# A change to a kernel

A Trainium2 kernel in raw Bass. Each change is traced through the code before it is run; then its result is given, and at the end why.

## The inputs

The reference program's inputs, by name, type and shape:

~~~text
x: float32 [6250, 256]
src: int32 [200000]
dst: int32 [200000]
L0_gnn_Wv: float32 [256, 256]
L0_gnn_bv: float32 [256]
L0_gnn_wq: float32 [256]
L0_gnn_bq: float32 []
L0_gnn_wk: float32 [256]
L0_gnn_bk: float32 []
L1_gnn_W1: float32 [256, 256]
L1_gnn_W2: float32 [256, 256]
L1_gnn_b: float32 [256]
~~~

## The kernel

This version passes the check below. Parts that the changes do not touch are left out, as marked.

~~~python
import concourse.bass as bass
from concourse import mybir
from contextlib import ExitStack
N, D, E = 6250, 256, 200000
P = 125
# ... lines 6 to 11 stand in the diff
ONE, QC, RS = D, D + 1, D
EC = E // P
G = 5
NG, GB = N // G, P // G
WG = 256
GC = 5
NC = GB // GC
KEYS = G * NB
FG = 5
# ... lines 21 to 26 left out
HC = 500
NODST = 7000.0
UP = 1
MAGIC = 12582912.0
def gnn(nc, x, src, dst, Wv, bv, wq, bq, wk, bk, W1, W2, b1, out):
# ... lines 32 to 42 left out
    tab1 = nc.dram_tensor("tab1", (N, TW), f32).ap()
    x1d = nc.dram_tensor("x1d", (N, D), f32).ap()
    ctx = ExitStack()
    with ctx:
# ... lines 47 to 103 left out
        mv = sb("mv", [P, NB, 2])
        rstd = sb("rstd", [P, NB])
        nmr = sb("nmr", [P, NB])
        rstd1 = sb("rstd1", [P, NB])
        nmr1 = sb("nmr1", [P, NB])
# ... lines 109 to 112 left out
        rso = sb("rso", [P, NB])
        filled = sb("filled", [P, NB])
        stats = sb("stats", [P, NB, 6])
        hn = [sb(f"hn{h}", [P, D]) for h in range(2)]
        hT = [sb(f"hT{h}", [128, 4, P]) for h in range(2)]
        trow = [sb(f"trow{h}", [P, TW]) for h in range(2)]
        junk = sb("junk", [P, D])
        xt = [sb(f"xt{h}", [P, D]) for h in range(2)]
        x1t = [sb(f"x1t{h}", [P, D]) for h in range(2)]
        U, F = x1t, hn
# ... lines 123 to 126 left out
        sf = sb("sf", [P, 6])
# ... lines 128 to 141 left out
        XH = NB // 2
# ... lines 143 to 156 left out
        assert NB * D + 3 * EC <= 2 * ROWS
# ... lines 158 to 161 left out
        split = piece(0, NB * 3 * D // 2, bf16).rearrange("p (t c) -> p t c", c=3 * D)
        CW = P * NB // 2
        counts = [piece(NB * 3 * D // 2 + h * CW, CW, bf16).rearrange("p (s u) -> p u s", u=NB) for h in range(2)]
        assert NB * 3 * D // 2 + 2 * CW <= 2 * ROWS + 2 * WTS
        f_in = [count[:, h * 2 * FG * D:(h + 1) * 2 * FG * D].bitcast(f32).rearrange("p (t d) -> p t d", d=D)
                for h in range(2)] if 4 * FG * D <= P * NB else None
        rest = dT[:, 0:2 * FG * D // 2 * 2].bitcast(f32).rearrange("p (t d) -> p t d", d=D)
        ps_q = pb("ps_q", [128, 512])
        ps_k = pb("ps_k", [128, 512])
        ps_m = pb("ps_m", [128, 512])
        ps_h = pb("ps_h", [128, 512])
        ps_a = [pb(f"ps_a{h}", [128, 512]) for h in range(2)]
        ps_t = pb("ps_t", [128, 4, 128])
        ps_o = pb("ps_o", [128, 512])
        ps_key = [ps[:].rearrange("p (c n) -> p c n", n=128)[:, :, 0:P] for ps in (ps_k, ps_h)]
        ps_ct = [ps_t[:].rearrange("p a b -> p (a b)")[0:P, 0:2 * KEYS], ps_o[0:P, 0:2 * KEYS]]
# ... lines 178 to 183 stand in the diff
            edge_in0 edge_in1 ndl_made0 ndl_made1 sq_made0 sq_made1 got00 got01 got10 got11
            used00 used01 used10 used11 half_max qT_made m3_made ke_made me_made ohT_made dst16_out zero_out dT_in acc_in0 acc_in1 acc_out0 acc_out1 acc_made0 acc_made1 lw_made w_read k3_made dve_f
            e_made0 e_made1 w_made00 w_made01 w_made10 w_made11 corr_in corr_made
            oh_made hist_ps hist_made x_in_l0 x_in_l1 x1_made0 x1_made1 std1_in std1_made
            scaled1 f_made0 f_made1 f_out0 f_out1 x1_out0 x1_out1 deg_made sod_made rs_made rs_out
            eq_made x1_in0 x1_in1 f2_made0 f2_made1 up_made upT_made upT_copied o_ps o_read ss_made norm_made
            y_out0 y_out1 y_made0 y_made1 settled dve_c pool_c fin_used""".split()
        S = {n: sem(n) for n in names}
        counters = """used00 used01 used10 used11 ndl_made0 ndl_made1 x1_made0 x1_made1 f_made0 f_made1
            hist_ps hist_made y_made0 y_made1 upT_made upT_copied o_read hT_made h_row
            w_made00 w_made01 w_made10 w_made11 acc_made0 acc_made1 me_made ring_full d_sum0 d_sum1 ring_used ct_copied
            up_made up_made c_made c_made b_made fin_used fin_used ring_used ring_used ct_copied deg_part deg_part""".split()
        stores = "x1_out0 x1_out1 f_out0 f_out1 y_out0 y_out1 pre_tab acc_out0 acc_out1 ct_out0 ct_out1".split()
        def flat(t):
            return t.rearrange("p a b -> p (a b)")
        def over_tiles(col, n, w):
            return col.unsqueeze(1).to_broadcast([col.shape[0], n, w])
        def over_slots(col, n, w):
            return col.unsqueeze(2).to_broadcast([col.shape[0], n, w])
        def v_bank(h, c, u):
            return (h + c + u) % 2
        def settle(eng):
            eng.sem_inc(S["settled"], 1)
# ... lines 207 to 211 left out
        def _(sp):
# ... lines 213 to 233 left out
            sp.dma_start(st_row[:, 0:NG], startd.unsqueeze(0)).then_inc(S["start_in"], 16)
# ... lines 235 to 237 left out
            with sp.Fori(0, XH) as p:
                for h in range(2):
                    sp.wait_ge(S["h_row"], UP + 2 * p + h + 1)
                    sp.dma_start(tab0[bass.ds((2 * p + h) * P, P), :], trow[h][:]).then_inc(S["pre_tab"], 16)
            sp.wait_ge(S["windows_out"], 16)
            R, RD, RG, G1 = rounds(sp)
# ... lines 244 to 247 left out
            def window(r, b, k, h, c):
                e0 = sp.value_load(wind[0:1, bass.ds(r * NB + b, 1)], min_val=0, max_val=E)
                sp.wait_ge(S[f"w_made{h}{c}"], UP + k)
                sp.dma_start(edge[h][:], edges[bass.ds(e0, WIN), :].rearrange("(p e) c -> p e c", p=128)) \
                    .then_inc(S[f"edge_in{h}"], 16)
                return e0
            def sums_so_far(b, k, h):
                sp.wait_ge(S[f"acc_made{h}"], UP + k)
                settle(sp)
                sp.wait_ge(S[f"acc_out{h}"], 16 + 16 * k)
                sp.dma_start(acc_old[h][:], accd[bass.ds(b * P, P), :]).then_inc(S[f"acc_in{h}"], 16)
            with sp.Fori(0, R) as r:
                with sp.Fori(0, XH) as p:
                    k = r * XH + p
                    for h in range(2):
                        e0 = window(r, 2 * p + h, k, h, 0)
                        sp.wait_ge(S["me_made"], UP + 2 * k + h)
                        sp.dma_start(dT[:], dst16[bass.ds(e0, WIN)].unsqueeze(0).to_broadcast([P, WIN])) \
                            .then_inc(S["dT_in"], 16)
                        sp.wait_ge(S[f"x1_made{h}"], UP + k)
                        sp.dma_start(xt[h][:], x[bass.ds((2 * p + h) * P, P), :]).then_inc(S[f"x_in_l{h}"], 16)
                        sums_so_far(2 * p + h, k, h)
            KR = R * XH
# ... lines 271 to 289 stand in the diff
                with sp.Fori(0, XH) as p:
                    for h in range(2):
                        sp.wait_ge(S[f"d_sum{h}"], UP + p)
                        sp.dma_start(counts[h].rearrange("p u s -> p s u").rearrange("p s u -> p (s u)"),
                                     countd[bass.ds(2 * p + h, 1), :, :].rearrange("a p c -> p (a c)")) \
                            .then_inc(S[f"ct_in{h}"], 16)
                        sp.wait_ge(S[f"y_made{h}"], UP + p)
                        sp.dma_start(xt[h][:], x1d[bass.ds((2 * p + h) * P, P), :]).then_inc(S[f"x1_in{h}"], 16)
            with sp.If(G1 > 0):
                for h in range(2):
# ... lines 300 to 306 stand in the diff
            with sp.If(G1 > 0), sp.Fori(0, RG) as r:
                with sp.Fori(0, XH) as p:
                    k = r * XH + p + KR
                    for h in range(2):
                        window(r, 2 * p + h, k, h, 1)
                        sp.wait_ge(S[f"y_made{h}"], UP + r * XH + p)
                        sp.dma_start(xt[h][:], x1d[bass.ds((2 * p + h) * P, P), :]).then_inc(S[f"x1_in{h}"], 16)
                        sums_so_far(2 * p + h, k, h)
            for h in range(2):
                sp.wait_ge(S[f"y_out{h}"], 16 + (RD + RG) * XH * 16)
                sp.wait_ge(S[f"acc_out{h}"], 16 + (R + RG) * XH * 16)
            settle(sp)
        @block.gpsimd
        def _(pool):
            nc.gpsimd.iota(slot_i[:], [[1, 128]], base=0, channel_multiplier=0).then_inc(S["iotas"], 1)
            nc.gpsimd.iota(part_i[:], [[0, 1]], base=0, channel_multiplier=1).then_inc(S["iotas"], 1)
            nc.gpsimd.iota(base_i[:], [[P, NB]], base=0, channel_multiplier=0).then_inc(S["iotas"], 1)
            nc.gpsimd.iota(rstep_i[:], [[WIN, RMAX + 1]], base=0, channel_multiplier=0).then_inc(S["iotas"], 1)
# ... lines 325 to 335 left out
            for h in range(2):
                nc.gpsimd.memset(trow[h][:, D:TW], 0.0).then_inc(S["pool_c"], 1)
                pool.wait_ge(S["pool_c"], h + 1)
                nc.gpsimd.memset(trow[h][:, ONE:ONE + 1], 1.0).then_inc(S["iotas"], 1)
# ... lines 340 to 351 left out
            nc.gpsimd.tensor_scalar(tmp_hi, srcs, 0.5, 1.0 / P, ALU.add, ALU.mult).then_inc(S["pool_c"], 1)
# ... lines 353 to 376 left out
            R, RD, RG, G1 = rounds(pool)
            def gather(r, table, k0):
                with pool.Fori(0, XH) as p:
                    k = k0 + p
                    for h in range(2):
                        pool.wait_ge(S[f"edge_in{h}"], 16 * (k + 1))
                        for c in range(2):
                            pool.wait_ge(S[f"used{h}{c}"], UP + k)
                            settle(pool)
                            for t in range(c * TC, (c + 1) * TC):
# ... lines 387 to 390 left out
            with pool.Fori(0, R) as r:
                gather(r, tab0, r * XH)
            with pool.If(G1 > 0), pool.Fori(0, RG) as r:
                pool.wait_ge(S["rs_out"], 16)
                gather(r, tab1, r * XH + R * XH)
        @block.vector
        def _(dve):
# ... lines 398 to 404 left out
            own(V.tensor_copy(pairs[:, :, 1:2].bitcast(f32), dsts.unsqueeze(2)))
            V.tensor_copy(spl_s[:], pairs[:, 0:EC:SPL, 1:2].bitcast(f32).rearrange("p e c -> p (e c)")).then_inc(S["split_made"], 1)
            V.tensor_copy(pairs[:, :, 0:1], srcs.unsqueeze(2)).then_inc(S["pairs_made"], 1)
# ... lines 408 to 414 left out
            own(V.tensor_scalar(base_s[:], base[:], SCALE, None, ALU.mult))
# ... lines 416 to 420 left out
            own(V.tensor_scalar(gneg[:], thc[:], -float(NB), None, ALU.mult))
            for h in range(2):
                dve.wait_ge(S[f"x_in{h}"], 16)
                for t in range(XH):
                    last = V.bn_stats(stats[:, h * XH + t, :], xs[h][:, t, :])
                own(last)
            for t in range(NB):
                last = V.bn_aggr(mv[:, t, :], stats[:, t, :])
            own(last)
            own(V.tensor_scalar(nmr[:].unsqueeze(2), mv[:, :, 1:2], 1e-5, None, ALU.add))
            V.tensor_scalar(nmr[:], nmr[:], 1.0, None, ALU.mult).then_inc(S["pre_std"], 1)
            dve.wait_ge(S["pre_rstd"], 1)
            own(V.reciprocal(rstd[:], rstd[:]))
            own(V.tensor_tensor(nmr[:].unsqueeze(2), mv[:, :, 0:1], rstd[:].unsqueeze(2), ALU.mult))
            V.tensor_scalar(nmr[:], nmr[:], -1.0, None, ALU.mult).then_inc(S["pre_scaled"], 1)
            dve.wait_ge(S["lohi"], 1)
            V.scalar_tensor_tensor(out=key_pairs[:, :, 1:2], in0=dsts.unsqueeze(2), scalar=float(NB),
                                   in1=tmp_hi.unsqueeze(2), op0=ALU.mult, op1=ALU.add).then_inc(S["lohi"], 1)
            own(V.scalar_tensor_tensor(out=key_pairs[:, :, 0:1], in0=tmp_hi.unsqueeze(2), scalar=-float(P),
                                       in1=srcs.unsqueeze(2), op0=ALU.mult, op1=ALU.add))
# ... lines 441 to 443 left out
            own(V.tensor_scalar(gs[:, 1, :], gs[:, 0, :], float(SPL), None, ALU.mult))
# ... lines 445 to 458 left out
            own(V.tensor_tensor(gap[:], st_row[:, GB:NG + 1:GB], st_row[:, 0:NG:GB], ALU.subtract))
# ... lines 460 to 463 left out
            own(V.tensor_tensor(steps_row, st_row[:, 1:NG + 1], st_row[:, 0:NG], ALU.subtract))
# ... lines 465 to 467 left out
            own(V.tensor_tensor(flags[:, 1:2], flags[:, 5:6], flags[:, 6:7], ALU.mult))
            own(V.tensor_scalar(flags[:, 3:4], flags[:, 1:2], -1.0, 1.0, ALU.mult, ALU.add))
            own(V.tensor_tensor(flags[:, 2:3], flags[:, 0:1], flags[:, 3:4], ALU.mult))
# ... lines 471 to 475 left out
            with dve.Fori(0, XH) as p:
                for h in range(2):
# ... lines 478 to 483 left out
                    own(V.tensor_tensor(trow[h][:, 0:D], ps_a[h][0:P, 0:D], bv_s[:], ALU.add))
                    own(V.tensor_tensor_reduce(out=junk[:], in0=trow[h][:, 0:D], in1=wq_s[:], scale=1.0, scalar=0.0,
                                               op0=ALU.mult, op1=ALU.add, accum_out=sm[:, 0:1]))
                    own(V.tensor_tensor_reduce(out=junk[:], in0=trow[h][:, 0:D], in1=wk_s[:], scale=1.0, scalar=0.0,
                                               op0=ALU.mult, op1=ALU.add, accum_out=sm[:, 1:2]))
                    V.tensor_scalar(trow[h][:, QC:QC + 1], sm[:, 0:1], bqk[:, 0:1], None, ALU.add).then_inc(S["h_row"], 1)
                    own(V.tensor_scalar(kcol[:, bass.ds(t, 1)], sm[:, 1:2], bqk[:, 1:2], None, ALU.add))
                    assert made[0] == n_own
# ... lines 492 to 494 left out
            own(V.tensor_tensor(k_rest[:], kcol[:], k3[:, :, 0], ALU.subtract))
            own(V.tensor_copy(k3[:, :, 1], k_rest[:]))
            own(V.tensor_tensor(k_rest[:], k_rest[:], k3[:, :, 1], ALU.subtract))
            V.tensor_copy(k3[:, :, 2], k_rest[:]).then_inc(S["k3_made"], 1)
            for j in range(NG // P):
# ... lines 500 to 503 left out
                own(V.tensor_scalar(xt[h][:].unsqueeze(2), wedge[h][:, :, 1:2], gneg[:, j:j + 1], -1.0, ALU.add, ALU.max))
                own(V.tensor_scalar(xt[h][:], xt[h][:], float(KEYS), None, ALU.min))
# ... lines 506 to 508 left out
            R, RD, RG, G1 = rounds(dve)
            start += NB * n_own + 4 + 2 * (NG // P)
            n_own, n_fin = 47, 7
            dve.wait_ge(S["keys_made"], NG // P)
            finished = [0, 0]
            def own_f(ins):
                finished[0] += 1
                ins.then_inc(S["dve_f"], 1)
                dve.wait_ge(S["dve_f"], finished[1] + finished[0])
            def near(b, k, h):
                dve.wait_ge(S[f"edge_in{h}"], 16 * (k + 1))
                V.tensor_scalar(ndl[h][:].unsqueeze(2), edge[h][:, :, 1:2].bitcast(f32), -SCALE,
                                base_s[:, bass.ds(b, 1)], ALU.mult, ALU.add).then_inc(S[f"ndl_made{h}"], 1)
            def look_up(b, k, h):
                dve.wait_ge(S["dT_in"], 16 * (2 * k + h + 1))
                V.tensor_scalar(dT[:].bitcast(bf16), dT[:], node[:, bass.ds(b, 1)], None, ALU.is_equal) \
                    .then_inc(S["ohT_made"], 1)
            def one_hots(i, b, c):
                n, at0 = NC * i + c, SLOTS[c] * GC * 2
                dve.wait_ge(S["ring_used"], n + (2, 2, -1, 1, 1)[c])
                V.tensor_tensor(oh_low[:, at0 * P:(at0 + 2 * GC) * P].rearrange("p (g a s) -> p g a s", a=2, s=P),
                                slot_b[:, 0:P].unsqueeze(1).unsqueeze(1).to_broadcast([128, GC, 2, P]),
                                keys[:, 0:2, bass.ds(b * GB + c * GC, GC)].rearrange("p a g -> p g a").unsqueeze(3)
# ... lines 532 to 538 left out
            def weigh(b, k, h, behind):
                i, col = 2 * k + h, bass.ds(b, 1)
# ... lines 541 to 544 left out
                for t in range(T):
                    if t % TC == 0:
                        dve.wait_ge(S[f"got{h}{t // TC}"], TC * 16 * (k + 1))
                    q_t = rows[h][:, t, QC:QC + 1]
                    if t < 2:
                        ins = V.tensor_scalar(qm[:, t, :], w[:, t, 0:P], q_t, None, ALU.subtract)
                    else:
                        ins = V.scalar_tensor_tensor(out=qm[:, t % 2, :], in0=w[:, t, :], scalar=q_t,
                                                     in1=qm[:, t % 2, :], op0=ALU.subtract, op1=ALU.min)
# ... lines 554 to 560 left out
                own(V.scalar_tensor_tensor(out=e[:, 2, :], in0=e[:, 1, :], scalar=0.2, in1=e[:, 1, :],
                                           op0=ALU.mult, op1=ALU.max))
                dve.wait_ge(S["qT_made"], i + 1)
                own(V.tensor_reduce(sc[:, 0:1], ps_q[0:P, 0:128], AX.X, ALU.min))
                own(V.scalar_tensor_tensor(out=sc[:, 1:2], in0=sc[:, 0:1], scalar=-1.0, in1=kcol[:, col],
                                           op0=ALU.mult, op1=ALU.add))
                own(V.scalar_tensor_tensor(out=sc[:, 2:3], in0=sc[:, 1:2], scalar=0.2, in1=sc[:, 1:2],
                                           op0=ALU.mult, op1=ALU.max))
                own(V.tensor_tensor(sc[:, 3:4], sc[:, 2:3], mcol[:, col], ALU.max))
                own(V.tensor_copy(m3[:, 0:1], sc[:, 3:4]))
                own(V.tensor_tensor(sc[:, 4:5], sc[:, 3:4], m3[:, 0:1], ALU.subtract))
                own(V.tensor_copy(m3[:, 1:2], sc[:, 4:5]))
                own(V.tensor_tensor(sc[:, 5:6], sc[:, 4:5], m3[:, 1:2], ALU.subtract))
                V.tensor_copy(m3[:, 2:3], sc[:, 5:6]).then_inc(S["m3_made"], 1)
                V.tensor_tensor(corr[h][:, 0:1], mcol[:, col], sc[:, 3:4], ALU.subtract).then_inc(S["corr_in"], 1)
                dve.wait_ge(S["corr_in"], i + 1)
                own(V.tensor_tensor(mcol[:, col], sc[:, 3:4], sc[:, 3:4], ALU.max))
                dve.wait_ge(S["ring_full"], UP + NC * i)
                own(V.tensor_scalar(kb[:], keys[:, 2:4, bass.ds(b * GB, GB)], 0.0, None, ALU.add))
                one_hots(i, b, 0)
                if behind:
                    finish(*behind)
# ... lines 583 to 587 left out
                V.tensor_tensor(e[:, 5, :], e[:, 2, :], e[:, 4, :], ALU.subtract).then_inc(S["lw_made"], 1)
                assert made[0] == n_own, made[0]
            def finish(b, k, h):
                i, col = 2 * k + h, bass.ds(b, 1)
                finished[0], finished[1] = 0, i * n_fin
# ... lines 593 to 595 left out
                dve.wait_ge(S[f"acc_out{h}"], 16 + 16 * k)
                V.scalar_tensor_tensor(out=acc_new[h][:], in0=acc_old[h][:], scalar=corr[h][:, 1:2],
                                       in1=ps_a[h][0:P, 0:D + 1], op0=ALU.mult, op1=ALU.add) \
                    .then_inc(S[f"acc_made{h}"], 1)
                dve.wait_ge(S[f"acc_made{h}"], UP + k + 1)
                own_f(V.tensor_scalar(sf[:, 0:1], acc_new[h][:, D:D + 1], 1e-30, None, ALU.max))
                own_f(V.tensor_scalar(filled[:, col], acc_new[h][:, D:D + 1], 0.0, None, ALU.is_gt))
# ... lines 603 to 630 stand in the diff
                    one_hots(2 * k + h, b, c)
                if after:
                    near(*after)
            with dve.Fori(0, R) as r:
                near(0, r * XH, 0)
                near(1, r * XH, 1)
                look_up(0, r * XH, 0)
                step(0, r * XH, 0, (1, r * XH, 1), (2, r * XH + 1, 0), None)
                with dve.Fori(0, XH - 2) as p:
                    k = r * XH + p
                    step(2 * p + 1, k, 1, (2 * p + 2, k + 1, 0), (2 * p + 3, k + 1, 1), (2 * p, k, 0))
                    step(2 * p + 2, k + 1, 0, (2 * p + 3, k + 1, 1), (2 * p + 4, k + 2, 0), (2 * p + 1, k, 1))
                k = r * XH + XH - 1
                step(NB - 3, k - 1, 1, (NB - 2, k, 0), (NB - 1, k, 1), (NB - 4, k - 1, 0))
# ... lines 645 to 651 stand in the diff
            steps0 = R * NB
            start0 = start + steps0 * n_own
            made[0], made[1] = 0, start0
            with dve.If(G1 > 0):
                dve.wait_ge(S["deg_read"], 1)
                settle(dve)
                dve.wait_ge(S["g_src_in"], 16)
# ... lines 659 to 661 left out
                own_g(V.tensor_scalar(g_hi, g_src, 0.5, 1.0 / P, ALU.add, ALU.mult), 1)
# ... lines 663 to 665 left out
                own_g(V.scalar_tensor_tensor(out=g_lo, in0=g_hi, scalar=-float(P), in1=g_src,
                                             op0=ALU.mult, op1=ALU.add), 5)
                own_g(V.memset(outdeg[:], 0.0), 6)
                with dve.Fori(0, NB) as b:
                    cols = bass.ds(b * HT, HT)
                    dve.wait_ge(S["hist_made"], UP + b)
                    V.tensor_tensor(oh_lo, over_tiles(slot_b[0:P, 0:P], HT, P),
                                    over_slots(g_lo[:, cols], HT, P), ALU.is_equal).then_inc(S["oh_made"], 1)
                    V.tensor_tensor(oh_hi, over_tiles(slot_b[0:P, 0:NB], HT, NB),
                                    over_slots(g_hi[:, cols], HT, NB), ALU.is_equal).then_inc(S["oh_made"], 1)
                    dve.wait_ge(S["hist_ps"], UP + b + 1)
                    V.tensor_tensor(outdeg[:], ps_h[0:P, 0:NB], outdeg[:], ALU.add).then_inc(S["hist_made"], 1)
# ... lines 678 to 686 stand in the diff
                dve.wait_ge(S[f"y_out{h}"], 16 + 16 * j)
                own(V.scalar_tensor_tensor(out=y[h][:], in0=ps_o[0:P, 0:D], scalar=filled[:, bass.ds(b, 1)],
                                           in1=b1_s[:], op0=ALU.mult, op1=ALU.add))
                dve.sem_inc(S["o_read"], 1)
                own(V.scalar_tensor_tensor(out=y[h][:], in0=y[h][:], scalar=0.01, in1=y[h][:],
                                           op0=ALU.mult, op1=ALU.max))
                V.tensor_tensor_reduce(out=junk[:], in0=y[h][:], in1=y[h][:], scale=1.0, scalar=0.0,
                                       op0=ALU.mult, op1=ALU.add, accum_out=sm[:, 0:1]).then_inc(S["ss_made"], 1)
                dve.wait_ge(S["norm_made"], i + 1)
                own(V.tensor_scalar(sm[:, 1:2], sm[:, 2:3], 1e-12, None, ALU.max))
                own(V.reciprocal(sm[:, 3:4], sm[:, 1:2]))
                dve.wait_ge(S[f"x1_in{h}"], 16 * (j + 1))
                own(V.scalar_tensor_tensor(out=y[h][:], in0=y[h][:], scalar=sm[:, 3:4], in1=xt[h][:],
                                           op0=ALU.mult, op1=ALU.add))
                dve.sem_inc(S[f"y_made{h}"], 1)
            with dve.If(RD > 0):
# ... lines 703 to 717 stand in the diff
                        V.tensor_tensor(split[:, bass.ds(n * FG, FG), 2 * D:3 * D], rest,
                                        split[:, bass.ds(n * FG, FG), D:2 * D], ALU.subtract).then_inc(S["c_made"], 1)
                def combine(p, h):
                    col = bass.ds(2 * p + h, 1)
                    dve.wait_ge(S[f"d_sum{h}"], UP + p + 1)
                    dve.wait_ge(S[f"f2_made{h}"], p + 1)
                    V.scalar_tensor_tensor(out=U[h][:], in0=ps_a[h][0:P, 0:D], scalar=rso[:, col], in1=F[h][:],
                                           op0=ALU.mult, op1=ALU.add).then_inc(S["up_made"], 1)
                    V.scalar_tensor_tensor(out=F[h][:], in0=ps_a[h][0:P, 0:D], scalar=rso[:, col], in1=F[h][:],
                                           op0=ALU.mult, op1=ALU.mult).then_inc(S["up_made"], 1)
                def embed(p, h):
# ... lines 729 to 731 left out
                    assert made[0] == 5, made[0]
                combine(0, 0)
                with dve.Fori(0, XH - 1) as p:
# ... lines 735 to 742 left out
            with dve.If(G1 > 0), dve.Fori(0, RG) as r:
                with dve.Fori(0, XH) as p:
                    j = r * XH + p
                    k = j + R * XH
                    for h in range(2):
                        i, b = 2 * j + h, 2 * p + h
                        col = bass.ds(b, 1)
# ... lines 750 to 753 left out
                        V.tensor_scalar(ndl[h][:].unsqueeze(2), edge[h][:, :, 1:2].bitcast(f32), base[:, col], None,
                                        ALU.subtract).then_inc(S["dve_c"], 1)
# ... lines 756 to 759 left out
                        for c in range(2):
                            part_ = w[:, c * TC:(c + 1) * TC, :]
                            dve.wait_ge(S[f"got{h}{c}"], TC * 16 * (k + 1))
                            V.tensor_tensor(part_, part_,
                                            rows[h][:, c * TC:(c + 1) * TC, RS:RS + 1].to_broadcast([128, TC, P]),
                                            ALU.mult).then_inc(S[f"w_made{h}{c}"], 1)
# ... lines 766 to 769 left out
                        V.scalar_tensor_tensor(out=av, in0=acc_old[h][:, 0:D], scalar=later[0:P, bass.ds(r, 1)],
                                               in1=ps_a[h][0:P, 0:D], op0=ALU.mult, op1=ALU.add) \
                            .then_inc(S[f"acc_made{h}"], 1)
                        dve.wait_ge(S[f"acc_made{h}"], UP + k + 1)
                        dve.wait_ge(S[f"f2_made{h}"], j + 1)
                        V.scalar_tensor_tensor(out=U[h][:], in0=av, scalar=rso[:, col], in1=F[h][:],
                                               op0=ALU.mult, op1=ALU.add).then_inc(S["up_made"], 1)
                        V.scalar_tensor_tensor(out=F[h][:], in0=av, scalar=rso[:, col], in1=F[h][:],
                                               op0=ALU.mult, op1=ALU.mult).then_inc(S["up_made"], 1)
                        emit(i, j, h, b)
                        assert made[0] == n_own, made[0]
        @block.scalar
        def _(act):
            A = nc.scalar
            for w_s, w_d in ((Wv_s, Wv), (W1_s, W1), (W2_s, W2)):
                act.dma_start(w_s[:], w_d.rearrange("(c p) n -> p c n", p=128)).then_inc(S["consts_in"], 16)
            for r_s, r_d in ((bv_s, bv), (wq_s, wq), (wk_s, wk), (b1_s, b1)):
                act.dma_start(r_s[:], r_d.unsqueeze(0).to_broadcast([P, D])).then_inc(S["consts_in"], 16)
            for c, s_d in enumerate((bq, bk)):
                act.dma_start(bqk[:, c:c + 1], s_d.unsqueeze(0).to_broadcast([P, 1])).then_inc(S["consts_in"], 16)
            for n, name in enumerate(stores):
                act.dma_start(primed[:, n:n + 1], bq.unsqueeze(0)).then_inc(S[name], 16)
            act.wait_ge(S["pre_std"], 1)
            A.activation(rstd[:], nmr[:], ACT.Sqrt).then_inc(S["pre_rstd"], 1)
            act.wait_ge(S["pre_scaled"], 1)
            def normalized(t):
                if t >= 2:
                    act.wait_ge(S["hn_T"], t - 1)
                A.activation(hn[t % 2][:], xs[t // XH][:, t % XH, :], ACT.Relu, bias=nmr[:, t:t + 1],
                             scale=rstd[:, t:t + 1]).then_inc(S["hn_made"], 1)
            normalized(0)
            for t in range(NB):
                if t + 1 < NB:
                    normalized(t + 1)
# ... lines 804 to 806 left out
                A.activation(hT[t % 2][:, 0:2, :], ps_tt[t % 2][:, 0:2, 0:P], ACT.Copy).then_inc(S["hT_made"], 1)
            act.wait_ge(S["windows_out"], 16)
            R, RD, RG, G1 = rounds(act)
            def distances(b, k, h, c):
                act.wait_ge(S[f"ndl_made{h}"], UP + k + 1)
                act.wait_ge(S[f"used{h}{c}"], UP + k)
                for t in range(c * TC, (c + 1) * TC):
                    last = A.activation(wts[h][:, t, :], slot[:, 0:P], ACT.Square, bias=ndl[h][:, t:t + 1], scale=SCALE)
                if c == 1:
                    last.then_inc(S[f"sq_made{h}"], 1)
            def copy_counts(i, h, c):
                for u in range(3):
                    v, g = 3 * (NC * i + c) + u, c * GC + 2 * u
                    width = (2 if u < 2 else 1) * KEYS
                    act.wait_ge(S["ct_ps"], v + 1)
                    if c in (0, 2) and u == 0:
                        act.wait_ge(S["deg_part"], 1 + 2 * i + c // 2)
                        settle(act)
                        act.wait_ge(S[f"ct_out{c // 2}"], 16 + 16 * i)
                    A.activation(count[:, g * KEYS:g * KEYS + width], ps_ct[v_bank(h, c, u)][:, 0:width], ACT.Copy) \
                        .then_inc(S["ct_copied"], 1)
            def store_counts(b, i, part_):
# ... lines 829 to 831 left out
                act.dma_start(countd[bass.ds(b, 1), :, cols].rearrange("a p c -> p (a c)"), count[:, cols]) \
                    .then_inc(S[f"ct_out{part_}"], 16)
            def weights(b, k, h):
                i = 2 * k + h
                A.activation(corr[h][:, 1:2], corr[h][:, 0:1], ACT.Exp).then_inc(S["corr_made"], 1)
                act.wait_ge(S["lw_made"], i + 1)
# ... lines 838 to 871 stand in the diff
                    copy_counts(i, h, c)
                store_counts(b, i, 1)
                if ahead:
                    distances(*ahead, 1)
            with act.Fori(0, R) as r:
                for h in range(2):
                    for c in range(2):
                        distances(h, r * XH, h, c)
                step(0, r * XH, 0, (2, r * XH + 1, 0), None)
                with act.Fori(0, XH - 2) as p:
                    k = r * XH + p
                    step(2 * p + 1, k, 1, (2 * p + 3, k + 1, 1), (2 * p, k, 0))
                    step(2 * p + 2, k + 1, 0, (2 * p + 4, k + 2, 0), (2 * p + 1, k, 1))
                k = r * XH + XH - 1
# ... lines 886 to 896 stand in the diff
                             scale=rstd1[:, bass.ds(b, 1)]).then_inc(S[f"f2_made{h}"], 1)
            def copy_turned(i, h):
                act.wait_ge(S["upT_made"], UP + i + 1)
                A.activation(hT[h][:], ps_t[:, :, 0:P], ACT.Copy).then_inc(S["upT_copied"], 1)
            def store(i, b, j, h):
                act.wait_ge(S["ss_made"], i + 1)
                A.activation(sm[:, 2:3], sm[:, 0:1], ACT.Sqrt).then_inc(S["norm_made"], 1)
                act.wait_ge(S[f"y_made{h}"], UP + j + 1)
                act.dma_start(out[bass.ds(b * P, P), :], y[h][:]).then_inc(S[f"y_out{h}"], 16)
            with act.If(RD > 0):
# ... lines 907 to 922 stand in the diff
                    for h in range(2):
                        i = 2 * p + h
                        copy_turned(i, h)
                        store(i, i, p, h)
                        relu(i + 2, p + 1, h)
# ... lines 928 to 933 stand in the diff
                    for h in range(2):
                        i, b = 2 * j + h, 2 * p + h
                        act.wait_ge(S["upT_made"], UP + i)
                        relu(b, j, h)
                        copy_turned(i, h)
                        act.wait_ge(S[f"acc_made{h}"], UP + j + R * XH + 1)
                        act.dma_start(accd[bass.ds(b * P, P), :], acc_new[h][:]).then_inc(S[f"acc_out{h}"], 16)
                        store(i, b, j, h)
        @block.tensor
        def _(pe):
# ... lines 944 to 969 left out
            with pe.Fori(0, XH - 1) as p:
# ... lines 971 to 977 left out
            for j in range(NG // P):
# ... lines 979 to 981 left out
                    pe.wait_ge(S["keys_made"], j - 1)
                for half in range(2):
                    e0 = half * 128
                    TE.transpose(ps_key[h][:, half, :], wedge[h][:, e0:e0 + 128, 0], ident[0:P, 0:P])
                    last = TE.transpose(ps_key[h][:, 2 + half, :], xt[h][:, e0:e0 + 128], ident[0:P, 0:P])
                last.then_inc(S["keyT"], 1)
# ... lines 988 to 996 stand in the diff
            def count_edges(i, h, c):
                n = NC * i + c
                pe.wait_ge(S["ring_full"], UP + n + 1)
                for g in range(GC):
                    u = g // 2
                    if g % 2 == 0:
# ... lines 1003 to 1012 left out
                    elif g % 2:
                        last.then_inc(S["ct_ps"], 1)
            def sum_counts(i, part_, final=False):
                c0, c1 = ((0, 2), (2, NC))[part_]
                pe.wait_ge(S["ct_copied"], 2 + 3 * (NC * i + c1))
                for at in range(c0 * GC * KEYS, c1 * GC * KEYS, HC):
                    width = min(HC, c1 * GC * KEYS - at)
                    last = TE.matmul(ps_h[0:P, 0:width], ident_b[:], count[:, at:at + width], start=False,
                                     stop=final and at + HC >= c1 * GC * KEYS)
                last.then_inc(S["deg_part"], 1)
            def look_up_k(b, i):
                pe.wait_ge(S["ohT_made"], i + 1)
                for t in range(T):
                    last = TE.matmul(ps_k[:, 3 * t:3 * t + 3], dst_hot[:, t, :], k3[:, bass.ds(b, 1), :]
# ... lines 1027 to 1032 left out
                pe.wait_ge(S["m3_made"], i + 1)
                for t in range(T):
                    last = TE.matmul(ps_m[:, 3 * t:3 * t + 3], dst_hot[:, t, :], m3[:], start=True, stop=True)
                last.then_inc(S["me_made"], 1)
            def step(b, k, h, ahead, final=False):
                i = 2 * k + h
                count_edges(i, h, 0)
# ... lines 1040 to 1050 stand in the diff
                    count_edges(i, h, c)
                sum_counts(i, 1, final)
            dst_hot = dT[:].bitcast(bf16).rearrange("s (e t) -> s t e", t=T)
            with pe.Fori(0, R) as r:
                look_up_k(0, r * NB)
                turn_q(r * NB)
                look_up_m(r * NB)
# ... lines 1058 to 1060 left out
                with pe.Fori(0, XH - 1) as p:
# ... lines 1062 to 1067 left out
            with pe.If(G1 > 0), pe.Fori(0, NB) as b:
# ... lines 1069 to 1086 left out
            def dense(p, h, read):
                pe.wait_ge(S[f"ct_in{h}"], 16 * (p + 1))
                pe.wait_ge(S["up_made"], read)
                for u in range(NB):
                    for c in range(3):
                        last = TE.matmul(ps_a[h][0:P, 0:D], counts[h][:, u, :], split[:, u, c * D:(c + 1) * D],
                                         start=(u == 0 and c == 0), stop=(u == NB - 1 and c == 2))
                last.then_inc(S[f"d_sum{h}"], 1)
            with pe.If(RD > 0):
                pe.wait_ge(S["c_made"], 2 + NB // FG)
                dense(0, 0, 2)
                with pe.Fori(0, XH - 1) as p:
# ... lines 1099 to 1101 left out
                    transform(2 * p + 1, 1)
                dense(XH - 1, 1, 2 + 4 * (XH - 1))
                transform(NB - 2, 0)
                transform(NB - 1, 1)
            with pe.If(G1 > 0), pe.Fori(0, RG) as r:
                with pe.Fori(0, XH) as p:
                    j = r * XH + p
# ... lines 1109 to 1115 stand in the diff
def kernel(**inputs):
    import numpy as _np
    import concourse.bacc as _bacc
    from concourse import mybir as _mybir
    from concourse.bass_utils import run_bass_kernel_spmd as _run
    nc = _bacc.Bacc("TRN2", target_bir_lowering=False, num_devices=1)
# ... lines 1122 to 1132 left out
~~~

## The check

Each version is built for the chip and then run in the instruction-level simulator with its race detector on. The run must end, and the outputs must be finite and agree with the reference within bounds. A version can fail by a data race, a semaphore race, a deadlock, NaN or inf, wrong values, a read of memory that it has not written, or a refusal by the build. The simulator fills memory that was never written with NaN and refuses most reads of bytes that still belong to an earlier tile. The race detector takes semaphore waits and drains, with what follows from them, as order. Queue order serves between TensorE's matmuls and transposes, except in the row-tile case below; on another engine it does not order a compute instruction's write after an earlier compute instruction's read, whatever the distance. It also counts as data races, when nothing orders them, two engines on one PSUM bank and 32-partition quadrant, reads included; two matmuls from different row tiles of one tiling mode into one bank and quadrant; and two Pool instructions in which different Q7 cores both read or both write the same 16 partitions, the cores being counted from each operand's start partition. A wait on an engine's compute instruction covers its earlier compute instructions. Most reads of SBUF or PSUM bytes last written under another tensor's name are refused, padding included.

## Change 1, to the kernel above

~~~diff
--- before.py
+++ after.py
@@ -6,6 +6,7 @@
 NB = N // P
 T = 34
 TC = T // 2
+TF = 7
 WIN = T * 128
 RMAX = -(-E // WIN)
 TW = 260
@@ -178,6 +179,7 @@
         ps_tt = [ps_t[:], ps_o[:].rearrange("p (c n) -> p c n", n=128)]
         names = """edges_in consts_in x_in0 x_in1 xhalf iotas dve_iota pairs_made pairs_out pads_made split_made compared counted
             gst_made key_out wedge_in0 wedge_in1 key_made keyT keys_made ring_full ring_used ct_ps ct_copied ct_out0 ct_out1 deg_part deg_ps deg_read g_src_in dve_g
+            v_made w_first0 w_first1 g_x1_in0 g_x1_in1
             ct_in0 ct_in1 fin0 fin1 a_made r_made b_made c_made d_sum0 d_sum1
             split_out split_in chunk_at chunk_in start_made start_out start_in windows_made windows_out lohi
             pre_std pre_rstd pre_scaled hn_made hn_T hT_made h_ps h_row pre_tab
@@ -271,19 +273,17 @@
             for h in range(2):
                 sp.wait_ge(S[f"x1_out{h}"], 16 + KR * 16)
                 settle(sp)
-                sp.wait_ge(S[f"f_out{h}"], 16 + KR * 16)
-                settle(sp)
             for h in range(2):
                 sp.wait_ge(S[f"ct_out{h}"], 16 + 16 * R * NB)
                 settle(sp)
             sp.wait_ge(S["deg_ps"], R)
             settle(sp)
             with sp.If(RD > 0):
-                tab1_v = tab1.rearrange("(t p) c -> p t c", p=P)
+                x1_v = x1d.rearrange("(t p) c -> p t c", p=P)
                 with sp.Fori(0, NB // FG // 2) as g:
                     for h in range(2):
                         sp.wait_ge(S["fin_used"], 2 * g + h + 1)
-                        sp.dma_start(f_in[h], tab1_v[:, bass.ds((2 * g + h) * FG, FG), 0:D]).then_inc(S[f"fin{h}"], 16)
+                        sp.dma_start(f_in[h], x1_v[:, bass.ds((2 * g + h) * FG, FG), :]).then_inc(S[f"fin{h}"], 16)
                 for h in range(2):
                     sp.wait_ge(S[f"used{h}1"], UP + KR)
                     settle(sp)
@@ -300,7 +300,16 @@
                     sp.wait_ge(S[f"used{h}1"], UP + KR)
                     settle(sp)
                 sp.dma_start(g_src, src.rearrange("(p e) -> p e", p=P)).then_inc(S["g_src_in"], 16)
-                sp.wait_ge(S["rs_made"], 1)
+                for h in range(2):
+                    sp.wait_ge(S[f"x1_made{h}"], UP + KR)
+                    settle(sp)
+                with sp.Fori(0, XH) as p:
+                    for h in range(2):
+                        sp.wait_ge(S[f"f_made{h}"], UP + p)
+                        sp.dma_start(xt[h][:], x1d[bass.ds((2 * p + h) * P, P), :]).then_inc(S[f"g_x1_in{h}"], 16)
+                for h in range(2):
+                    sp.wait_ge(S[f"f_out{h}"], 16 + 16 * XH)
+                sp.wait_ge(S["rs_made"], 5)
                 with nc.allow_non_contiguous_dma(reason="one column of the table"):
                     sp.dma_start(tab1.rearrange("(t p) c -> p t c", p=P)[:, :, RS:RS + 1], rso[:].unsqueeze(2)) \
                         .then_inc(S["rs_out"], 16)
@@ -603,28 +612,17 @@
                 own_f(V.reciprocal(sf[:, 1:2], sf[:, 0:1]))
                 dve.wait_ge(S[f"x_in_l{h}"], 16 * (k + 1))
                 dve.wait_ge(S[f"x1_out{h}"], 16 + 16 * k)
-                dve.wait_ge(S[f"f_made{h}"], UP + k)
                 own_f(V.scalar_tensor_tensor(out=x1t[h][:], in0=acc_new[h][:, 0:D], scalar=sf[:, 1:2],
                                              in1=xt[h][:], op0=ALU.mult, op1=ALU.add))
                 dve.sem_inc(S[f"x1_made{h}"], 1)
                 own_f(V.bn_stats(stats[:, 0, :], x1t[h][:]))
                 settle(dve)
-                own_f(V.bn_aggr(mv[:, 0, :], stats[:, 0, :]))
-                V.tensor_scalar(sf[:, 2:3], mv[:, 0, 1:2], 1e-5, None, ALU.add).then_inc(S["std1_in"], 1)
-                assert finished[0] == n_fin - 1, finished[0]
-            def normalized(b, k, h):
-                i, col = 2 * k + h, bass.ds(b, 1)
-                dve.wait_ge(S["std1_made"], i + 1)
-                finished[0], finished[1] = n_fin - 1, i * n_fin
-                own_f(V.reciprocal(rstd1[:, col], sf[:, 3:4]))
-                V.scalar_tensor_tensor(out=nmr1[:, col], in0=mv[:, 0, 0:1], scalar=-1.0, in1=rstd1[:, col],
-                                       op0=ALU.mult, op1=ALU.mult).then_inc(S["scaled1"], 1)
-                dve.wait_ge(S["scaled1"], i + 1)
+                own_f(V.bn_aggr(sf[:, 4:6], stats[:, 0, :]))
+                own_f(V.tensor_scalar(mv[:, col, :].rearrange("p a c -> p (a c)"), sf[:, 4:6], 0.0, None, ALU.add))
+                assert finished[0] == n_fin, finished[0]
             def step(b, k, h, ahead, after, behind):
                 weigh(b, k, h, behind)
                 one_hots(2 * k + h, b, 2)
-                if behind:
-                    normalized(*behind)
                 if ahead:
                     look_up(*ahead)
                 for c in range(3, NC):
@@ -645,7 +643,6 @@
                 step(NB - 2, k, 0, (NB - 1, k, 1), None, (NB - 3, k - 1, 1))
                 step(NB - 1, k, 1, None, None, (NB - 2, k, 0))
                 finish(NB - 1, k, 1)
-                normalized(NB - 1, k, 1)
             dve.wait_ge(S["deg_ps"], R)
             V.tensor_reduce(outdeg[:], ps_h[0:P, 0:HC].rearrange("p (s u) -> p u s", u=NB), AX.X, ALU.add) \
                 .then_inc(S["deg_read"], 1)
@@ -678,9 +675,18 @@
                 dve.wait_ge(S["hist_made"], UP + NB)
             dve.wait_ge(S["deg_read"], 1)
             V.tensor_scalar(outdeg[:], outdeg[:], 1.0, None, ALU.max).then_inc(S["deg_made"], 1)
-            dve.wait_ge(S["sod_made"], 1)
+            dve.wait_ge(S["dve_f"], R * NB * n_fin)
+            settle(dve)
+            V.tensor_scalar(nmr[:].unsqueeze(2), mv[:, :, 1:2], 1e-5, None, ALU.add).then_inc(S["deg_made"], 1)
+            dve.wait_ge(S["sod_made"], 2)
             V.reciprocal(rso[:], sod[:]).then_inc(S["rs_made"], 1)
-            dve.wait_ge(S["rs_made"], 1)
+            V.reciprocal(rstd1[:], rstd[:]).then_inc(S["rs_made"], 1)
+            dve.wait_ge(S["rs_made"], 2)
+            V.scalar_tensor_tensor(out=nmr1[:].unsqueeze(2), in0=mv[:, :, 0:1], scalar=-1.0, in1=rstd1[:].unsqueeze(2),
+                                   op0=ALU.mult, op1=ALU.mult).then_inc(S["rs_made"], 1)
+            dve.wait_ge(S["rs_made"], 3)
+            V.tensor_tensor(rstd[:], rstd1[:], rso[:], ALU.mult).then_inc(S["rs_made"], 1)
+            V.tensor_tensor(nmr[:], nmr1[:], rso[:], ALU.mult).then_inc(S["rs_made"], 1)
             n_pre = made[0]
             def emit(i, j, h, b):
                 dve.wait_ge(S["o_ps"], i + 1)
@@ -703,15 +709,10 @@
                 with dve.Fori(0, NB // FG // 2) as g:
                     for h in range(2):
                         n = 2 * g + h
-                        dve.wait_ge(S[f"fin{h}"], 16 * (g + 1))
                         dve.wait_ge(S["a_made"], n + 1)
                         dve.wait_ge(S["c_made"], n + 2)
-                        for t in range(FG):
-                            last = V.scalar_tensor_tensor(
-                                out=rest[:, t, :], in0=f_in[h][:, t, :], scalar=rso[:, bass.ds(n * FG + t, 1)],
-                                in1=split[:, bass.ds(n * FG + t, 1), 0:D].rearrange("p a d -> p (a d)"),
-                                op0=ALU.mult, op1=ALU.subtract)
-                        last.then_inc(S["r_made"], 1)
+                        V.tensor_tensor(rest, f_in[h], split[:, bass.ds(n * FG, FG), 0:D], ALU.subtract) \
+                            .then_inc(S["r_made"], 1)
                         dve.wait_ge(S["r_made"], n + 1)
                         dve.sem_inc(S["fin_used"], 1)
                         dve.wait_ge(S["b_made"], UP + n + 1)
@@ -838,34 +839,25 @@
                 for t in range(T):
                     last = A.activation(wts[h][:, t, :], wts[h][:, t, :], ACT.Exp, bias=ew[h][:, 5, t:t + 1],
                                         scale=-1.0)
+                    if t == TF - 1:
+                        last.then_inc(S[f"w_first{h}"], 1)
                     if t % TC == TC - 1:
                         last.then_inc(S[f"w_made{h}{t // TC}"], 1)
-            def deviation(b, k, h):
-                i = 2 * k + h
-                act.wait_ge(S["std1_in"], i + 1)
-                A.activation(sf[:, 3:4], sf[:, 2:3], ACT.Sqrt).then_inc(S["std1_made"], 1)
+            def store_sums(b, k, h):
                 rows_of = bass.ds(b * P, P)
+                act.wait_ge(S[f"acc_made{h}"], UP + k + 1)
                 act.dma_start(accd[rows_of, :], acc_new[h][:]).then_inc(S[f"acc_out{h}"], 16)
+                act.wait_ge(S[f"x1_made{h}"], UP + k + 1)
                 act.dma_start(x1d[rows_of, :], x1t[h][:]).then_inc(S[f"x1_out{h}"], 16)
-            def normalize(b, k, h):
-                i, col = 2 * k + h, bass.ds(b, 1)
-                act.wait_ge(S["scaled1"], i + 1)
-                act.wait_ge(S[f"f_out{h}"], 16 + 16 * k)
-                A.activation(trow[h][:, 0:D], x1t[h][:], ACT.Relu, bias=nmr1[:, col],
-                             scale=rstd1[:, col]).then_inc(S[f"f_made{h}"], 1)
-                act.wait_ge(S[f"f_made{h}"], UP + k + 1)
-                act.dma_start(tab1[bass.ds(b * P, P), :], trow[h][:]).then_inc(S[f"f_out{h}"], 16)
             def step(b, k, h, ahead, behind):
                 i = 2 * k + h
                 copy_counts(i, h, 0)
-                if behind:
-                    deviation(*behind)
                 copy_counts(i, h, 1)
                 store_counts(b, i, 0)
+                if behind:
+                    store_sums(*behind)
                 act.wait_ge(S["corr_in"], i + 1)
                 weights(b, k, h)
-                if behind:
-                    normalize(*behind)
                 if ahead:
                     distances(*ahead, 0)
                 for c in range(2, NC):
@@ -886,11 +878,11 @@
                 step(NB - 3, k - 1, 1, (NB - 1, k, 1), (NB - 4, k - 1, 0))
                 step(NB - 2, k, 0, None, (NB - 3, k - 1, 1))
                 step(NB - 1, k, 1, None, (NB - 2, k, 0))
-                deviation(NB - 1, k, 1)
-                normalize(NB - 1, k, 1)
-            act.wait_ge(S["deg_made"], 1)
+                store_sums(NB - 1, k, 1)
+            act.wait_ge(S["deg_made"], 2)
             A.activation(sod[:], outdeg[:], ACT.Sqrt).then_inc(S["sod_made"], 1)
-            act.wait_ge(S["rs_made"], 1)
+            A.activation(rstd[:], nmr[:], ACT.Sqrt).then_inc(S["sod_made"], 1)
+            act.wait_ge(S["rs_made"], 5)
             def relu(b, j, h):
                 act.wait_ge(S[f"x1_in{h}"], 16 * (j + 1))
                 A.activation(F[h][:], xt[h][:], ACT.Relu, bias=nmr1[:, bass.ds(b, 1)],
@@ -907,16 +899,29 @@
                 for h in range(2):
                     act.wait_ge(S[f"used{h}1"], UP + R * XH)
                     settle(act)
-                with act.Fori(0, NB // FG // 2) as g:
-                    for h in range(2):
-                        n = 2 * g + h
-                        act.wait_ge(S[f"fin{h}"], 16 * (g + 1))
-                        for t in range(FG):
-                            last = A.activation(split[:, bass.ds(n * FG + t, 1), 0:D].rearrange("p a d -> p (a d)"),
-                                                f_in[h][:, t, :], ACT.Copy, scale=rso[:, bass.ds(n * FG + t, 1)])
-                        last.then_inc(S["a_made"], 1)
-                        act.wait_ge(S["r_made"], n + 1)
-                        A.activation(split[:, bass.ds(n * FG, FG), D:2 * D], rest, ACT.Copy).then_inc(S["b_made"], 1)
+                def high(g, h):
+                    n = 2 * g + h
+                    act.wait_ge(S[f"fin{h}"], 16 * (g + 1))
+                    for t in range(FG):
+                        col = bass.ds(n * FG + t, 1)
+                        last = A.activation(f_in[h][:, t, :], f_in[h][:, t, :], ACT.Relu, bias=nmr[:, col], scale=rstd[:, col])
+                    last.then_inc(S["v_made"], 1)
+                    act.wait_ge(S["v_made"], n + 1)
+                    A.activation(split[:, bass.ds(n * FG, FG), 0:D], f_in[h], ACT.Copy).then_inc(S["a_made"], 1)
+                def middle(g, h):
+                    n = 2 * g + h
+                    act.wait_ge(S["r_made"], n + 1)
+                    A.activation(split[:, bass.ds(n * FG, FG), D:2 * D], rest, ACT.Copy).then_inc(S["b_made"], 1)
+                last_g = NB // FG // 2 - 1
+                high(0, 0)
+                with act.Fori(0, last_g) as g:
+                    high(g, 1)
+                    middle(g, 0)
+                    high(g + 1, 0)
+                    middle(g, 1)
+                high(last_g, 1)
+                middle(last_g, 0)
+                middle(last_g, 1)
                 relu(0, 0, 0)
                 relu(1, 0, 1)
                 with act.Fori(0, XH - 1) as p:
@@ -928,6 +933,15 @@
                 for h in range(2):
                     copy_turned(NB - 2 + h, h)
                     store(NB - 2 + h, NB - 2 + h, XH - 1, h)
+            with act.If(G1 > 0), act.Fori(0, XH) as p:
+                for h in range(2):
+                    b = 2 * p + h
+                    act.wait_ge(S[f"g_x1_in{h}"], 16 * (p + 1))
+                    act.wait_ge(S[f"f_out{h}"], 16 + 16 * p)
+                    A.activation(trow[h][:, 0:D], xt[h][:], ACT.Relu, bias=nmr1[:, bass.ds(b, 1)],
+                                 scale=rstd1[:, bass.ds(b, 1)]).then_inc(S[f"f_made{h}"], 1)
+                    act.wait_ge(S[f"f_made{h}"], UP + p + 1)
+                    act.dma_start(tab1[bass.ds(b * P, P), :], trow[h][:]).then_inc(S[f"f_out{h}"], 16)
             with act.If(G1 > 0), act.Fori(0, RG) as r:
                 with act.Fori(0, XH) as p:
                     j = r * XH + p
@@ -988,9 +1002,12 @@
             pe.wait_ge(S["keys_made"], NG // P)
             pe.wait_ge(S["h_row"], UP + NB)
             R, RD, RG, G1 = rounds(pe)
-            def sums(h, k, width, c):
-                pe.wait_ge(S[f"w_made{h}{c}"], UP + k + 1)
+            def sums(h, k, width, c, early):
                 for t in range(c * TC, (c + 1) * TC):
+                    if early and t == 0:
+                        pe.wait_ge(S[f"w_first{h}"], k + 1)
+                    elif t % TC == (TF if early and c == 0 else 0):
+                        pe.wait_ge(S[f"w_made{h}{c}"], UP + k + 1)
                     last = TE.matmul(ps_a[h][0:P, 0:width], wts[h][:, t, :], rows[h][:, t, 0:width],
                                      start=(t == 0), stop=(t == T - 1))
                 last.then_inc(S[f"used{h}{c}"], 1)
@@ -1040,11 +1057,11 @@
                 count_edges(i, h, 1)
                 if ahead:
                     look_up_k(*ahead)
-                sums(h, k, D + 1, 0)
+                sums(h, k, D + 1, 0, True)
                 sum_counts(i, 0)
                 if ahead:
                     turn_q(i + 1)
-                sums(h, k, D + 1, 1)
+                sums(h, k, D + 1, 1, True)
                 if ahead:
                     look_up_m(i + 1)
                 for c in range(2, NC):
@@ -1109,7 +1126,7 @@
                     k = j + R * XH
                     for h in range(2):
                         for c in range(2):
-                            sums(h, k, D, c)
+                            sums(h, k, D, c, False)
                         transform(2 * j + h, h)
 _INS = ["x", "src", "dst", "L0_gnn_Wv", "L0_gnn_bv", "L0_gnn_wq", "L0_gnn_bq", "L0_gnn_wk", "L0_gnn_bk",
         "L1_gnn_W1", "L1_gnn_W2", "L1_gnn_b"]
~~~

### Trace

1. Hunks, in order.
   - `TF = 7` is a constant.
   - `names` gains `v_made`, `w_first0/1`, `g_x1_in0/1`.
   - SP tail: the `f_out` wait goes, and dense loads `f_in` from `x1d` instead of `tab1`.
   - SP under G1: `x1_made` waits, a reload loop into `xt`, `f_out` waits, and `rs_made` 5.
   - DVE `finish`: the `f_made` wait goes, `bn_aggr` writes `sf[:, 4:6]`, a copy goes to `mv[:, col, :]`, and `normalized` is removed.
   - DVE tail: batched statistics through `nmr`, `rstd`, `rstd1`, `nmr1`, on `deg_made`, `sod_made`, `rs_made`.
   - DVE dense split: one `tensor_tensor` subtract.
   - ACT: `w_first` at t=6, `store_sums` in place of `deviation` and `normalize`, two square roots, pipelined `high`/`middle`, and a G1 loop that fills `tab1`.
   - PE: `sums` takes `early`.

2. Semaphore count. The printed `names` come to 146 with the five new ones, under the 256 on the core, of which some are reserved. None of the five is in `counters` or `stores`, so each starts at 0; their waits are `n + 1`, `k + 1` and `16 * (p + 1)`, which suits a zero start.

3. `finish` count. The `own_f` calls are now `sf 0`, `filled`, reciprocal, `x1t`, `bn_stats`, `bn_aggr` and the `mv` copy: 7. The assertion wants `n_fin` = 7, and i-th bases `i * n_fin` give 0, 7, 14. The end value for R=1 is 350, matching `dve.wait_ge(S["dve_f"], R * NB * n_fin)`. `sf` is `[P, 6]`, so columns 4:6 exist and hold the two values `bn_aggr` gives. `mv` is `[P, NB, 2]`; `[:, col, :]` flattens to `[P, 2]`. Every link waits through `own_f`, as same-engine read-after-write requires.

4. Does removing the `f_made` wait expose `x1t`? Its ACT reader, `normalize`, is gone. The remaining readers are `bn_stats`, waited by `own_f`, and the `x1d` store, waited by `S[f"x1_out{h}"], 16 + 16 * k`. At k=0 the primed 16 passes; at k=1, 32 needs the first store. That is enough. `acc_new` is held by `acc_out` in the same fashion.

5. `store_sums(b, k, h)` waits `acc_made` at `UP + k + 1`, then `x1_made` at `UP + k + 1`. `x1_made` is raised by `dve.sem_inc` after `own_f` has seen the `x1t` write complete. Each store is a single flight per semaphore: store k+1 needs `acc_made` k+1, and that DVE instruction waited for `acc_out` 16+16(k+1). The counts cannot mix.

6. Can the new position hang? ACT step i stands in `store_sums(i-1)` before `weights(i)`. DVE runs `finish(i-1)` inside `weigh(i)`, before the `lw_made` increment, and `finish` needs ACT's `weights(i-1)` (`corr` and, through PE, the sums), done a step earlier. The old `deviation` waited for the same `finish` even earlier in the ACT step, before `copy_counts(i, h, 1)`. Later placement adds no cycle. For the last tile DVE calls `finish(NB - 1, k, 1)` after the steps, and ACT's last `store_sums` follows its own last step.

7. Removed waits `std1_in`, `std1_made`, `scaled1`: could they have guarded `corr` or the exponent input? `corr[h][:, 1:2]` is read by DVE in `acc_new`, before ACT's next write, which waits `corr_in` of a later step. The exponent bias `ew[h]` for tile i is read before `w_made`; PE's `used` follows that. The waits at the head of `finish` are left out, but `acc_new` cannot be right without PE's sum, and that part is unchanged.

8. PE `sums`, early. c=0: t=0 waits `w_first{h}` k+1; t=7 waits `w_made{h}0` UP+k+1; t=17 (c=1, `t % TC` = 0) waits `w_made{h}1`. ACT raises `w_first` at t=6, covering tiles 0 to 6. PE reads 0..6 while ACT writes 7..16, disjoint tiles of `wts`. With `early` false the waits fall at t=0 and t=17.
   Does t=0 still cover `rows` and bank `ps_a[h]`? `w_first` follows `lw_made` of tile i, which follows DVE's `got{h}0/1` waits and `finish(i-2)`, the last reader of `ps_a[h]`, whose `acc_made` DVE waited for. `finish(i-1)` reads the other bank. Covered.

9. Tail chain. DVE writes `outdeg` and `nmr` (`deg_made` 1, 2). ACT waits 2 and writes `sod`, `rstd` (`sod_made` 1, 2). DVE waits 2, computes `rso` and `rstd1` (`rs_made` 2), waits 2, computes `nmr1` (3), waits 3, then overwrites `rstd` and `nmr` (4, 5). The overwrite of `nmr` comes after ACT's square root, closed by `sod_made` 2; that of `rstd` after the reciprocal, closed by `rs_made` 2. ACT waits 5 before using them. The early ACT reads of `rstd` and `nmr` lie before `hn`, PE and `h_row`, so they are ordered too.
   Values: `rso` is positive, so relu(rstd1·rso·x + nmr1·rso) equals rso·relu(rstd1·x + nmr1). That replaces the old multiply in the split, while `relu` into `F` keeps the unscaled pair.

10. Dense split. `NB // FG // 2` = 5, `last_g` = 4. ACT order of n: high 0; then high 1, middle 0, high 2, middle 1; ...; high 9, middle 8, middle 9.
    `fin_used` starts at 2. SP's load for n=2 waits 3, so it needs DVE's r of n=0, which needs only `a_made` 1. High 3 needs r of n=1, which needs `a_made` 2 and `c_made` 3; the latter needs `b_made` from middle 0, issued before high 2. The steady trip repeats this; no ring closes.
    `f_in` is rewritten in place and then read by ACT after `v_made` n+1, and by DVE after `a_made` n+1, a later ACT instruction. The next load waits for `fin_used`, sent after `r_made`. DVE's dropped `fin` wait is implied by `a_made`. `rest` for n+1 waits `c_made` n+3, whose instruction waited `b_made`.
    Both readers' shapes are `[P, 5, 256]`. `x1d` is complete, since SP passed `x1_out` 16 + KR·16.

11. G1 fill. SP waits `x1_made` UP+KR, so `xt`'s last DVE reader has finished. Load p waits `f_made` UP+p: p=0 passes, p=1 needs ACT's first read, p=24 the 24th. ACT waits `g_x1_in` 16(p+1) and `f_out` 16+16p before rewriting `trow`. SP then waits `f_out` 416 = 16+16·25 before the one-column store of `rso`, so that store follows the full rows; Pool gathers only after `rs_out`. The later `xt` loads follow the same SP waits.

12. Weighing. No fault was found on any printed path. The riskiest new access is PE reading `wts`, `rows` and writing `ps_a[h]` after only seven exponentials; `act.wait_ge(S["lw_made"], i + 1)` ahead of them and the `w_made` wait at t=7 close it. Some waits at the head of `finish` and `weigh` are not printed, which leaves some doubt. The forecast is that the version should pass.

Verdict before the run: it passes the check (chance of passing: 83 in 100).

### Result

The version failed with a semaphore race.

~~~text
SemaphoreRace: The program ends on core 0 but no engine of the core is ordered after these semaphore increments. Wait for each on core 0 before the program ends (a plain Pool drain also waits for Pool's own DMAs):
  semaphore $218 f_out0: Activation (I-4275) (incremented it to 16)
  semaphore $219 f_out1: Activation (I-4276) (incremented it to 16)
~~~

## Trying a fix

The message says that the first 16 counts of `f_out0` and `f_out1`, raised by Activation, have no engine ordered after them at the end. `stores` holds both names, and ACT's loop over `stores` sends one priming DMA for each, whatever the branch. The old SP line `sp.wait_ge(S[f"f_out{h}"], 16 + KR * 16)` stood outside any `If` and counted them. The change deleted it, and its remaining waits on `f_out`, in ACT's fill loop and in SP, lie under `G1 > 0`. The value 16 shows that no fill store ran, so neither wait did. Step 11 followed only the taken branch. The repair needs an unconditional wait for 16. SP's old place suits: the fill stores wait for `g_x1_in`, whose loads SP issues later, so their increments follow the wait. The other printed `stores` names in the tail, `x1_out`, `ct_out`, `y_out` and `acc_out`, keep unconditional waits.

~~~diff
--- before.py
+++ after.py
@@ -272,4 +272,6 @@
             KR = R * XH
             for h in range(2):
+                sp.wait_ge(S[f"f_out{h}"], 16)
+                settle(sp)
                 sp.wait_ge(S[f"x1_out{h}"], 16 + KR * 16)
                 settle(sp)
~~~

SP now waits for both priming increments on every path, so the end of the program is ordered after them. The wait cannot hang, because ACT issues those DMAs before its main work and they depend on nothing later. With `G1 > 0` the later counts up to 416 come from stores ordered behind SP's reload, so the wait for 16 does not race with them. The remaining risk is a second fault, in values or on the other branch, that this end-of-program error hid. Chance of passing: 88 in 100.

The patched version passed the check.

The run confirms the cure on the path it took, without G1; nothing was run on a chip. The order behind `g_x1_in` was argued, not tested. "The value 16 shows that no fill store ran" misreads the message: 16 is what the priming increment reached. That SP's wait for `16 + 16 * XH` would have ordered it shows the branch was skipped. No part of the change is given up; SP's closing loop beside `y_out` would serve too.

## Why change 1 failed

The rule that decides the case comes from the message: some engine must be ordered after every DMA's semaphore increment before the program ends. Before the change SP's unconditional wait covered the priming on every path, and ACT's wait in `normalize` covered it too wherever the loop over `R` runs; the change deletes both.

On a chip, only the checker objects. The Trainium skill's page "DMA: Bandwidth & Descriptors" says an HWDGE DMA uses the lowest-numbered engines, and that a semaphore increment lands only after every earlier write of its engine. The later `y_out` stores also come from ACT and share the first engine, and SP waits for their full count. This was not run.

The trace in hindsight. Step 1 recorded that "the `f_out` wait goes", and no later step asked which wait still covers the priming when `G1 > 0` is false. Step 2 examined the starting values of the five new names only. Step 11 traced `f_out` to 416 correctly, but inside the branch.

The printed code was enough: `stores`, the unconditional priming loop and the closing SP loop are all shown, and on the path without G1 the failed version lacks one wait for each of the two semaphores.

Step 4 listed the waits left on `x1t` and `acc_new` but made no such list for the semaphore that lost its waits. Step 12 therefore ranked the early PE read as the riskiest place when it was not the place that failed. Its "No fault was found on any printed path" claimed too much, because the path that skips `G1 > 0` is printed and was not followed to the end for `f_out`.

The recounted numbers hold: seven `own_f` calls, 350, and 416.

To carry over. When a change removes the waits on a semaphore that DMAs raise, or leaves them only inside a runtime branch, walk every path, the one that skips the branch included, and check that some engine is ordered after each DMA's increment made on it, priming DMAs included, before the program ends.
